# A change to a kernel

A Trainium2 kernel in Tile for eight cores. Each change is traced through the code before it is run; then its result is given, and at the end why.

## The inputs

From the reference program:

~~~python
kernel_name = 'mk_macaron_d1_jaxref_r8_591c04'
~~~

The reference program's inputs, by name, type and shape, before any split over the cores:

~~~text
L0_attn_x: bfloat16 [4, 512, 128]
L0_attn_Wa: bfloat16 [128, 16]
L0_attn_ba: bfloat16 [16]
L0_attn_We: bfloat16 [128, 16]
L0_attn_be: bfloat16 [16]
L0_attn_Wi: bfloat16 [128, 128]
L0_attn_Wo: bfloat16 [128, 128]
L0_attn_Wv: bfloat16 [128, 128]
L0_attn_Wout: bfloat16 [128, 128]
L0_attn_chi: bfloat16 [16]
L0_attn_beta_p: bfloat16 [16]
L0_attn_iv_p: bfloat16 [16]
L0_attn_ov_p: bfloat16 [16]
L0_ffn_gate_w: bfloat16 [128, 8]
L0_ffn_Wg: bfloat16 [8, 128, 256]
L0_ffn_Wu: bfloat16 [8, 128, 256]
L0_ffn_Wd: bfloat16 [8, 256, 128]
~~~

## The kernel

This version passes the check below.

~~~python
import ml_dtypes
import numpy as np
import concourse.bass as bass
import concourse.tile as tile
from concourse import mybir
from concourse.libnrt import (
    PhysicalAddress,
    get_dma_mask_from_physical,
    logical_to_physical_core_id,
    TRN2_NUM_CORES_PER_NODE as NODE,
)
BF = mybir.dt.bfloat16
F16 = mybir.dt.float16
F32 = mybir.dt.float32
ALU = mybir.AluOpType
AF = mybir.ActivationFunctionType
AX = mybir.AxisListType.X
BF_NP = ml_dtypes.bfloat16
N_ROUNDS = 5
FAN = 17
SAFE = 64.0
def input_shard_spec():
    return {"L0_attn_x": (("core_a", "core_b"), None, None)}
def _consts():
    p = np.arange(128)
    c32 = np.zeros((128, 128 + 8 + 8 * N_ROUNDS), np.float32)
    c32[:, :128] = np.eye(128)
    for r in range(N_ROUNDS):
        step = float(FAN) ** -(r + 1)
        c32[:, 128 + r] = -(p % 16 + 1) * step
        c32[p, 136 + 8 * r + p // 16] = step
    c16 = np.zeros((128, 4, 128), np.float16)
    c16[:, 0] = np.eye(128)
    c16[:, 1] = (p[:, None] // 16 == p[None, :] // 16)
    for g in range(4):
        c16[p, 3, 16 * g + 4 * g + p // 32] = 1.0
    for j in p:
        c16[j, 2, j ^ 4] = -1.0 if j % 8 < 4 else 1.0
    return c32, c16
def kernel(tc, ins, outs):
    nc = tc.nc
    out = outs[0]
    V, S, T, G = nc.vector, nc.scalar, nc.tensor, nc.gpsimd
    ET = mybir.EngineType
    def route(arm, rank):
        node = arm.logical - arm.logical % 8
        pd = logical_to_physical_core_id((node + rank) % NODE, arm.node_id_4, trn_type="TRN2")
        pa = PhysicalAddress.from_phys(pd, node_id=arm.node_id_4)
        return pa, get_dma_mask_from_physical(arm.pa.phys, pd)
    def peer_send(cc, dst, src, sem):
        n = None
        for arm in tc.SwitchCoreId([ET.Pool], n=4 * NODE):
            pa, mask = route(arm, arm.logical % 8 ^ 1)
            k = bin(mask).count("1")
            assert n in (None, k)
            n = k
            cc.remote_dma(dst, src, remote_sem=sem, pid=pa.pnc, routing_id=pa.rid, dma_engine_mask=mask)
        cc.wait_inc(sem, n, acquire=[dst])
    c32_np, c16_np = _consts()
    c32_d = nc.inline_tensor(c32_np, name="c32")
    c16_d = nc.inline_tensor(c16_np, name="c16")
    idb_d = nc.inline_tensor(np.eye(128).astype(BF_NP), name="idb")
    with (
        tc.sbuf_pool(name="const", bufs=1) as cp,
        tc.sbuf_pool(name="work", bufs=1) as wp,
        tc.sbuf_pool(name="rot", bufs=3) as rp,
        tc.psum_pool(name="psA", bufs=2) as pA,
        tc.psum_pool(name="psB", bufs=1) as pB,
        tc.psum_pool(name="psM", bufs=2) as pM,
    ):
        wrm = cp.tile([128, 512], BF, name="wrm")
        V.memset(wrm[:], 0.0)
        xb = cp.tile([128, 4, 128], BF, name="xb")
        for arm in tc.SwitchCoreId([ET.SP], n=4 * NODE):
            for k in range(2):
                hf = arm.logical % 2 ^ k
                nc.sync.dma_start(
                    out=xb[:, 2 * k : 2 * k + 2],
                    in_=ins["L0_attn_x"][0, 256 * hf : 256 * hf + 256].rearrange("(p c) d -> p c d", c=2))
        idb = cp.tile([128, 128], BF, name="idb")
        nc.scalar.dma_start(out=idb[:], in_=idb_d[:, :])
        gwb = cp.tile([128, 8], BF, name="gwb")
        nc.scalar.dma_start(out=gwb[:], in_=ins["L0_ffn_gate_w"][:, :])
        c32 = cp.tile([128, 136 + 8 * N_ROUNDS], F32, name="c32s")
        nc.scalar.dma_start(out=c32[:], in_=c32_d[:, :])
        c16 = cp.tile([128, 4, 128], F16, name="c16s")
        nc.scalar.dma_start(out=c16[:], in_=c16_d[:, :, :])
        S.preload_act_table_set("natural_log_exp_and_others")
        wg = cp.tile([128, 8, 256], BF, name="wg")
        wu = cp.tile([128, 8, 256], BF, name="wu")
        wd = cp.tile([128, 8, 2, 128], BF, name="wd")
        def load_experts(q):
            es = slice(4 * q, 4 * q + 4)
            nc.sync.dma_start(out=wg[:, es], in_=ins["L0_ffn_Wg"][es].rearrange("e d i -> d e i"))
            nc.sync.dma_start(out=wu[:, es], in_=ins["L0_ffn_Wu"][es].rearrange("e d i -> d e i"))
            nc.sync.dma_start(out=wd[:, es], in_=ins["L0_ffn_Wd"][es].rearrange("e (p h) d -> p e h d", h=2))
        load_experts(0)
        prm = cp.tile([128, 4], BF, name="prm")
        for i, nm in enumerate(["L0_attn_beta_p", "L0_attn_iv_p", "L0_attn_ov_p", "L0_attn_chi"]):
            src = ins[nm][:].unsqueeze(1).unsqueeze(2).to_broadcast([16, 8, 1])
            nc.sync.dma_start(out=prm[:, i : i + 1], in_=src)
        load_experts(1)
        wqk = cp.tile([128, 2, 128], BF, name="wqk")
        nc.sync.dma_start(out=wqk[:, 0], in_=ins["L0_attn_Wi"][:, :])
        nc.sync.dma_start(out=wqk[:, 1], in_=ins["L0_attn_Wo"][:, :])
        wv = cp.tile([128, 160], BF, name="wv")
        nc.sync.dma_start(out=wv[:, 0:128], in_=ins["L0_attn_Wv"][:, :])
        nc.sync.dma_start(out=wv[:, 128:144], in_=ins["L0_attn_We"][:, :])
        nc.sync.dma_start(out=wv[:, 144:160], in_=ins["L0_attn_Wa"][:, :])
        wo = cp.tile([128, 128], BF, name="wo")
        nc.sync.dma_start(out=wo[:], in_=ins["L0_attn_Wout"][:, :])
        brow = cp.tile([1, 160], BF, name="brow")
        G.memset(brow[:], 0.0)
        nc.sync.dma_start(out=brow[:, 128:144], in_=ins["L0_attn_be"][:].unsqueeze(0))
        nc.sync.dma_start(out=brow[:, 144:160], in_=ins["L0_attn_ba"][:].unsqueeze(0))
        id32 = c32[:, 0:128]
        ones32 = cp.tile([128, 128], F32, name="ones32")
        G.memset(ones32[:], 1.0)
        id16 = c16[:, 0]
        blk = c16[:, 1]
        gw = cp.tile([128, 8], F32, name="gw")
        onesrow = cp.tile([1, 128], BF, name="onesrow")
        G.memset(onesrow[:], 1.0)
        eps = cp.tile([128, 1], F32, name="eps")
        G.memset(eps[:], 1e-5)
        wqkz = cp.tile([128, 2, 16, 32], BF, name="wqkz")
        G.memset(wqkz[:], 0.0)
        va = [wp.tile([128, 2, 16, 10], F16, name=f"va{i}") for i in range(2)]
        for i in range(2):
            G.memset(va[i][:, :, :, 9:10], 1.0)
        affo = wp.tile([128, 2, 8], F32, name="affo")
        xTo = wp.tile([128, 256], F16, name="xTo")
        gath = wp.tile([128, 8, 256], BF, name="gath")
        V.memzero(gath[:])
        with tc.collective(
            replica_groups=[list(range(8))],
            shared_outs=[affo[:], xTo[:], gath[:]],
            sems=4,
        ) as cc, tc.manual_schedule(engines={ET.PE, ET.Activation, ET.DVE, ET.Pool}):
            wps = pM.tile([128, 512], F32, name="m", tag="m")
            for _ in range(4):
                T.matmul(wps[:], lhsT=wrm[:, 0:128], rhs=wrm[:], start=True, stop=True)
            def rstd(rs, mv):
                S.activation(out=rs, in_=mv, func=AF.Ln, bias=eps[:])
                S.activation(out=rs, in_=rs, func=AF.Exp, scale=-0.5)
            def center_gate():
                V.tensor_copy(gw[:], gwb[:])
                ps = pM.tile([128, 512], F32, name="m", tag="m")
                T.matmul(ps[:, 0:8], lhsT=ones32[:], rhs=gw[:], start=True, stop=True)
                V.scalar_tensor_tensor(out=gw[:], in0=ps[:, 0:8], scalar=-1.0 / 128, in1=gw[:], op0=ALU.mult, op1=ALU.add)
            def ffn(x, nt, idx, nm, tail):
                full = nt == 4
                st = wp.tile([128, nt, 6], F32, name="st" + nm)
                mv = wp.tile([128, nt, 2], F32, name="mv" + nm)
                rs = wp.tile([128, nt], F32, name="rs" + nm)
                x32 = wp.tile([128, nt, 128], F32, name="x32" + nm)
                raw = pM.tile([128, nt, 128], x.dtype, name="m", tag="m")
                for t in range(nt):
                    T.transpose(raw[:, t], x[:, t], idx)
                for t in range(nt):
                    V.bn_stats(st[:, t], x[:, t])
                for t in range(nt):
                    V.bn_aggr(mv[:, t], st[:, t])
                if full:
                    center_gate()
                S.copy(x32[:], raw[:])
                rstd(rs[:], mv[:, :, 1])
                lg = pM.tile([128, 512], F32, name="m", tag="m")
                lgv = lg[:, 0 : 8 * nt].rearrange("p (t e) -> p t e", e=8)
                for t in range(nt):
                    T.matmul(lgv[:, t], lhsT=x32[:, t], rhs=gw[:], start=True, stop=True)
                mx = wp.tile([128, nt], F32, name="mx" + nm)
                z = wp.tile([128, nt, 8], F32, name="z" + nm)
                aff = wp.tile([128, nt, 8], F32, name="aff" + nm)
                den = wp.tile([128, nt], F32, name="den" + nm)
                bc = lambda a: a.unsqueeze(2).to_broadcast([128, nt, 8])
                V.tensor_reduce(out=mx[:], in_=lgv, op=ALU.max, axis=AX)
                V.tensor_tensor(out=z[:], in0=lgv, in1=bc(mx[:]), op=ALU.subtract)
                V.tensor_tensor(out=z[:], in0=z[:], in1=bc(rs[:]), op=ALU.mult)
                S.activation(out=aff[:], in_=z[:], func=AF.Exp)
                if full:
                    sigmoids()
                S.preload_act_table(AF.Silu)
                xn = wp.tile([128, 2, 128], F16, name="xn" + nm)
                xps = pM.tile([128, 2, 128], F16, name="m", tag="m")
                V.tensor_scalar(out=xn[:, 0], in0=x[:, 0], scalar1=mv[:, 0, 0:1], scalar2=rs[:, 0:1],
                                op0=ALU.subtract, op1=ALU.mult)
                T.transpose(xps[:, 0], xn[:, 0], id16)
                V.tensor_reduce(out=den[:], in_=aff[:], op=ALU.add, axis=AX)
                V.reciprocal(den[:], den[:])
                rep = wp.tile([128, 4, 8, 16], F32, name="rep" + nm)
                if full:
                    V.tensor_tensor(out=rep[:], in0=aff[:].unsqueeze(3).to_broadcast([128, 4, 8, 16]),
                                    in1=den[:].unsqueeze(2).unsqueeze(3).to_broadcast([128, 4, 8, 16]), op=ALU.mult)
                    V.tensor_tensor(out=aff[:], in0=aff[:], in1=bc(den[:]), op=ALU.mult)
                else:
                    V.tensor_tensor(out=aff[:], in0=aff[:], in1=bc(den[:]), op=ALU.mult)
                    V.tensor_copy(rep[:, 0:2], aff[:].unsqueeze(3).to_broadcast([128, 2, 8, 16]))
                at = pB.tile([128, 4, 128], F32, name="at", tag="at")
                def aff_T(t):
                    T.transpose(at[:, t], rep[:, t].rearrange("p e j -> p (e j)"), id32)
                if not full:
                    peer_send(cc, affo[:], aff[:], cc.sems[2])
                V.tensor_scalar(out=xn[:, 1], in0=x[:, 1], scalar1=mv[:, 1, 0:1], scalar2=rs[:, 1:2],
                                op0=ALU.subtract, op1=ALU.mult)
                T.transpose(xps[:, 1], xn[:, 1], id16)
                for t in range(nt):
                    aff_T(t)
                x16 = wp.tile([128, 2, 128], F16, name="x16" + nm)
                V.tensor_copy(x16[:], xps[:])
                y = wp.tile([128, 2, 128, 4], F16, name="y" + nm)
                yw = wp.tile([128, 2, 128, 8], F16, name="yw" + nm)
                gus, yps, hs, sls = {}, {}, {}, {}
                def pe_gu(e):
                    if e > 7:
                        return
                    gus[e] = gu = pA.tile([128, 2, 2, 256], F32, name="a", tag="a")
                    for k, w in enumerate((wg, wu)):
                        for hf in range(2):
                            T.matmul(gu[:, k, hf], lhsT=w[:, e, hf::2], rhs=x16[:].rearrange("p t n -> p (t n)"),
                                     start=True, stop=True)
                def silu(e):
                    if e > 7:
                        return
                    sls[e] = rp.tile([128, 2, 256], F16, name="sl")
                    S.activation(out=sls[e][:], in_=gus[e][:, 0], func=AF.Silu)
                def back(e):
                    hs[e] = rp.tile([128, 2, 256], F16, name="h")
                    V.tensor_tensor(out=hs[e][:], in0=sls[e][:], in1=gus[e][:, 1], op=ALU.mult)
                    if e % 2 == 0:
                        yps[e // 2] = pB.tile([128, 2, 2, 128], F32, name="yp", tag="y")
                    for t in range(2):
                        for hf in range(2):
                            T.matmul(yps[e // 2][:, e % 2, t], lhsT=hs[e][:, hf, t * 128 : (t + 1) * 128], rhs=wd[:, e, hf],
                                     start=(hf == 0), stop=(hf == 1))
                    pe_gu(e + 2)
                def y_out(q):
                    S.copy(y[:, :, :, 2 * q : 2 * q + 2].rearrange("p t d e -> p e t d"), yps[q][:])
                def y_weigh(q):
                    for t in range(2):
                        V.tensor_tensor(out=yw[:, t, :, 2 * q : 2 * q + 2].rearrange("p d e -> p e d"), in0=yps[q][:, :, t],
                                        in1=w16[:, t, 2 * q : 2 * q + 2].unsqueeze(2).to_broadcast([128, 2, 128]),
                                        op=ALU.mult)
                lo = wp.tile([128, N_ROUNDS], F32, name="lo" + nm)
                thr = wp.tile([128, N_ROUNDS], F32, name="thr" + nm)
                bas = wp.tile([128, N_ROUNDS], F32, name="bas" + nm)
                cnt = wp.tile([128, N_ROUNDS], F32, name="cnt" + nm)
                ind = wp.tile([128, N_ROUNDS], F32, name="ind" + nm)
                ind16 = wp.tile([128, N_ROUNDS], F16, name="ind16" + nm)
                junk = wp.tile([128, 512], BF, name="junk" + nm)
                G.memset(lo[:, 0:1], 0.0)
                njv = lambda r: c32[:, 128 + r : 129 + r]
                G.tensor_tensor(out=bas[:, 0:1], in0=lo[:, 0:1], in1=njv(1), op=ALU.add)
                def count(r):
                    th = njv(0) if r == 0 else thr[:, r : r + 1]
                    S.activation(out=junk[:], in_=at[:], func=AF.Sign, bias=th, accum_out=cnt[:, r : r + 1])
                tb = pM.tile([128, 512], F32, name="m", tag="m")
                def update(r):
                    last = r + 1 == N_ROUNDS
                    if not last:
                        V.tensor_scalar(out=ind16[:, r : r + 1], in0=cnt[:, r : r + 1], scalar1=-257.0, scalar2=None, op0=ALU.is_ge)
                        jp = pM.tile([128, 512], F32, name="m", tag="m")
                        T.matmul(jp[:, 0:1], lhsT=blk, rhs=ind16[:, r : r + 1], start=True, stop=True)
                    V.tensor_scalar(out=ind[:, r : r + 1], in0=cnt[:, r : r + 1], scalar1=-257.0, scalar2=None, op0=ALU.is_ge)
                    T.matmul(tb[:, 0:8], lhsT=ind[:, r : r + 1].to_broadcast([128, 128]),
                             rhs=c32[:, 136 + 8 * r : 144 + 8 * r], start=(r == 0), stop=last)
                    if not last:
                        step = -(float(FAN) ** -(r + 1))
                        V.scalar_tensor_tensor(out=thr[:, r + 1 : r + 2], in0=jp[:, 0:1], scalar=step,
                                               in1=bas[:, r : r + 1], op0=ALU.mult, op1=ALU.add)
                        V.scalar_tensor_tensor(out=lo[:, r + 1 : r + 2], in0=jp[:, 0:1], scalar=step,
                                               in1=lo[:, r : r + 1], op0=ALU.mult, op1=ALU.add)
                        if r + 2 < N_ROUNDS:
                            V.tensor_tensor(out=bas[:, r + 1 : r + 2], in0=lo[:, r + 1 : r + 2], in1=njv(r + 2), op=ALU.add)
                w = wp.tile([128, 2, 8], F32, name="w" + nm)
                w16 = wp.tile([128, 2, 8], F16, name="w16" + nm)
                def weights():
                    V.tensor_tensor(out=w[:], in0=aff[:, 0:2], in1=tb[:, 0:8].unsqueeze(1).to_broadcast([128, 2, 8]), op=ALU.is_ge)
                    V.tensor_tensor(out=w16[:], in0=w[:], in1=aff[:, 0:2], op=ALU.mult)
                pe_gu(0)
                pe_gu(1)
                silu(0)
                k = 0
                if not full:
                    back(0)
                    silu(1)
                    back(1)
                    silu(2)
                    k = 2
                    V.tensor_copy(rep[:, 2:4], affo[:].unsqueeze(3).to_broadcast([128, 2, 8, 16]))
                    for t in range(2):
                        aff_T(2 + t)
                    y_out(0)
                count(0)
                for r in range(N_ROUNDS - 1):
                    update(r)
                    silu(k + 1)
                    count(r + 1)
                    back(k)
                    if k % 2 == 1 and k < 4:
                        y_out(k // 2)
                    k += 1
                update(N_ROUNDS - 1)
                weights()
                if k == 6:
                    y_weigh(2)
                while k < 8:
                    silu(k + 1)
                    back(k)
                    if k % 2 == 1:
                        y_weigh(k // 2)
                    k += 1
                    if k == 7:
                        tail()
                        for t in range(2):
                            V.tensor_tensor(out=yw[:, t, :, 0:4], in0=y[:, t],
                                            in1=w16[:, t, 0:4].unsqueeze(1).to_broadcast([128, 128, 4]), op=ALU.mult)
                acc = pM.tile([128, 2, 128], F32, name="m", tag="m")
                for t in range(2):
                    for e in range(8):
                        T.matmul(acc[:, t], lhsT=id16, rhs=yw[:, t, :, e], start=(e == 0), stop=(e == 7))
                return acc
            sg = cp.tile([128, 4], F32, name="sgp")
            gain = cp.tile([128, 1], F32, name="gain")
            ang = cp.tile([128, 2], F32, name="ang")
            cs = cp.tile([128, 2], F32, name="cs")
            rot = cp.tile([128, 2, 128], F16, name="rotm")
            def sigmoids():
                S.activation(out=sg[:, 0:3], in_=prm[:, 0:3], func=AF.Exp, scale=-1.0)
                S.activation(out=sg[:, 3:4], in_=prm[:, 3:4], func=AF.Exp, scale=-2.0)
            def rotation():
                V.tensor_scalar(out=sg[:], in0=sg[:], scalar1=1.0, scalar2=None, op0=ALU.add)
                V.reciprocal(sg[:], sg[:])
                G.tensor_scalar(out=ang[:, 0:1], in0=sg[:, 0:1], scalar1=-float(np.pi), scalar2=float(np.pi / 2),
                                op0=ALU.mult, op1=ALU.add)
                G.tensor_scalar(out=ang[:, 1:2], in0=sg[:, 0:1], scalar1=float(np.pi), scalar2=None, op0=ALU.mult)
                S.activation(out=cs[:], in_=ang[:], func=AF.Sin)
                S.preload_act_table_set("natural_log_exp_and_others")
                G.tensor_scalar(out=sg[:, 3:4], in0=sg[:, 3:4], scalar1=2.0, scalar2=-1.0, op0=ALU.mult, op1=ALU.add)
                G.tensor_mul(gain[:], sg[:, 1:2], sg[:, 2:3])
                G.tensor_mul(gain[:], gain[:], sg[:, 3:4])
                G.tensor_scalar(out=cs[:], in0=cs[:], scalar1=gain[:], scalar2=None, op0=ALU.mult)
                G.tensor_scalar(out=rot[:, 0], in0=c16[:, 2], scalar1=cs[:, 1:2], scalar2=None, op0=ALU.mult)
                G.tensor_scalar(out=rot[:, 1], in0=id16, scalar1=cs[:, 0:1], scalar2=None, op0=ALU.mult)
            G.tensor_copy(wqkz[:, :, :, 0:8], wqk[:].rearrange("p a (h i) -> p a h i", i=8))
            acc = ffn(xb, 4, idb[:], "f1", rotation)
            x1 = wp.tile([128, 2, 128], F32, name="x1")
            st = wp.tile([128, 2, 6], F32, name="sta")
            mv = wp.tile([128, 2, 2], F32, name="mva")
            rs = wp.tile([128, 2], F32, name="rsa")
            xn = wp.tile([128, 2, 128], F16, name="xna")
            xTt = wp.tile([128, 2, 128], F16, name="xTt")
            xT = xTt[:].rearrange("p t n -> p (t n)")
            xps = pM.tile([128, 2, 128], F16, name="m", tag="m")
            for t in range(2):
                V.scalar_tensor_tensor(out=x1[:, t], in0=acc[:, t], scalar=0.5, in1=xb[:, t], op0=ALU.mult, op1=ALU.add)
                V.bn_stats(st[:, t], x1[:, t])
                V.bn_aggr(mv[:, t], st[:, t])
                rstd(rs[:, t : t + 1], mv[:, t, 1:2])
            for t in range(2):
                V.tensor_scalar(out=xn[:, t], in0=x1[:, t], scalar1=mv[:, t, 0:1], scalar2=rs[:, t : t + 1],
                                op0=ALU.subtract, op1=ALU.mult)
                T.transpose(xps[:, t], xn[:, t], id16)
            V.tensor_copy(xTt[:], xps[:])
            peer_send(cc, xTo[:], xT, cc.sems[1])
            qT = wp.tile([128, 4, 256], F16, name="qT")
            kT = [wp.tile([128, 4, 256], F16, name=f"kT{i}") for i in range(2)]
            apr = wp.tile([128, 2, 16], F32, name="apr")
            def project(dst, which, src, half, cpy):
                ps = pA.tile([128, 2, 256], F32, name="a", tag="a")
                for g in range(2):
                    T.matmul(ps[:, g], lhsT=wqkz[:, which, 4 * (2 * half + g) : 4 * (2 * half + g) + 4].rearrange("p h i -> p (h i)"),
                             rhs=src, start=True, stop=True)
                cpy(dst[:, 2 * half : 2 * half + 2], ps[:])
            def values(i, src):
                n = 160 if i == 0 else 144
                ps = pM.tile([128, 512], F32, name="m", tag="m")
                pv = ps[:, 0 : 2 * n].rearrange("p (t n) -> p t n", n=n)
                for t in range(2):
                    T.matmul(pv[:, t], lhsT=src[:, t * 128 : (t + 1) * 128], rhs=wv[:, 0:n], start=True, stop=False)
                    T.matmul(pv[:, t], lhsT=onesrow[:], rhs=brow[:, 0:n], start=False, stop=True)
                ez = wp.tile([128, 2, n - 128], F32, name=f"ez{i}")
                S.activation(out=ez[:], in_=pv[:, :, 128:n], func=AF.Exp, scale=-1.0)
                V.tensor_scalar(out=ez[:], in0=ez[:], scalar1=1.0, scalar2=None, op0=ALU.add)
                ex = wp.tile([128, 2, 16], F32, name=f"ex{i}")
                V.reciprocal(ex[:], ez[:, :, 0:16])
                for t in range(2):
                    V.tensor_tensor(out=va[i][:, t, :, 0:8],
                                    in0=pv[:, t, 0:128].rearrange("p (h d) -> p h d", d=8),
                                    in1=ex[:, t].unsqueeze(2).to_broadcast([128, 16, 8]), op=ALU.mult)
                G.tensor_copy(va[i][:, :, :, 8], ex[:])
                if i == 0:
                    G.tensor_scalar(out=apr[:], in0=ez[:, :, 16:32], scalar1=1e-8, scalar2=None, op0=ALU.mult)
            project(qT, 0, xT, 0, V.tensor_copy)
            project(kT[0], 1, xT, 0, S.copy)
            av = pB.tile([128, 2, 16, 16], F32, name="av", tag="y")
            units = [(i, pr) for i in range(2) for pr in range(8)]
            sps = {}
            def scores(u):
                i, pr = units[u]
                sps[u] = sp = pA.tile([128, 2, 2, 256], F32, name="a", tag="a")
                for kt in range(2):
                    for z in range(2):
                        hd = 2 * pr + z
                        g, r = hd // 4, hd % 4
                        rows = slice(32 * r, 32 * r + 32)
                        T.matmul(sp[:, z, kt], lhsT=kT[i][rows, g, kt * 128 : (kt + 1) * 128], rhs=qT[rows, g],
                                 start=True, stop=True, tile_position=(32 * r, 0))
            def attend(u):
                i, pr = units[u]
                pe = rp.tile([128, 2, 2, 256], BF, name="pe")
                S.activation(out=pe[:], in_=sps[u][:], func=AF.Exp, scale=float(1.0 / np.sqrt(8.0)))
                return pe
            def weigh(u, pe):
                i, pr = units[u]
                for z in range(2):
                    hd = 2 * pr + z
                    for kt in range(2):
                        for qt in range(2):
                            T.matmul(av[:, qt, hd, 0:10], lhsT=pe[:, z, kt, qt * 128 : (qt + 1) * 128],
                                     rhs=va[i][:, kt, hd], start=(u == 0 and z == kt == qt == 0), stop=True,
                                     skip_group_check=True)
            sq = wp.tile([128, 3, 4, 256], F16, name="sq")
            nm = wp.tile([16, 3], F32, name="nm")
            bad = wp.tile([16, 1], F32, name="bad")
            badi = wp.tile([1, 1], mybir.dt.int32, name="badi")
            def norms(k, src):
                V.tensor_tensor(out=sq[:, k], in0=src[:], in1=src[:], op=ALU.mult)
                ps = pM.tile([128, 512], F32, name="m", tag="m")
                for g in range(4):
                    T.matmul(ps[0:16, 0:256], lhsT=c16[:, 3, 16 * g : 16 * g + 16], rhs=sq[:, k, g],
                             start=(g == 0), stop=(g == 3))
                V.tensor_reduce(out=nm[:, k : k + 1], in_=ps[0:16, 0:256], op=ALU.max, axis=AX)
            def range_flag():
                V.tensor_tensor(out=nm[:, 1:2], in0=nm[:, 1:2], in1=nm[:, 2:3], op=ALU.max)
                V.tensor_tensor(out=nm[:, 0:1], in0=nm[:, 0:1], in1=nm[:, 1:2], op=ALU.mult)
                V.tensor_scalar(out=bad[:], in0=nm[:, 0:1], scalar1=8.0 * SAFE * SAFE, scalar2=None, op0=ALU.is_le)
                V.tensor_scalar(out=bad[:], in0=bad[:], scalar1=-1.0, scalar2=1.0, op0=ALU.mult, op1=ALU.add)
                ps = pM.tile([128, 512], F32, name="m", tag="m")
                T.matmul(ps[0:1, 0:1], lhsT=bad[:], rhs=ones32[0:16, 0:1],
                         start=True, stop=True)
                V.tensor_copy(badi[:], ps[0:1, 0:1])
            def attend_with_max(av):
                sc = float(1.0 / np.sqrt(8.0))
                for hd in range(16):
                    g, r = hd // 4, hd % 4
                    rows = slice(32 * r, 32 * r + 32)
                    for qt in range(2):
                        sp = pA.tile([128, 2, 256], F32, name="s2", tag="a")
                        for i in range(2):
                            T.matmul(sp[:, i], lhsT=qT[rows, g, qt * 128 : (qt + 1) * 128], rhs=kT[i][rows, g],
                                     start=True, stop=True, tile_position=(32 * r, 0))
                        mx = rp.tile([128, 1], F32, name="mx")
                        V.tensor_reduce(out=mx[:], in_=sp[:], op=ALU.max, axis=mybir.AxisListType.XY, negate=True)
                        V.tensor_scalar(out=mx[:], in0=mx[:], scalar1=sc, scalar2=None, op0=ALU.mult)
                        pq = rp.tile([128, 2, 256], F16, name="pq")
                        S.activation(out=pq[:], in_=sp[:], func=AF.Exp, scale=sc, bias=mx[:])
                        tp = pM.tile([128, 4, 128], F16, name="m2", tag="m")
                        for k in range(4):
                            T.transpose(tp[:, k], pq[:, k // 2, (k % 2) * 128 : (k % 2) * 128 + 128], id16)
                        pk = rp.tile([128, 4, 128], F16, name="pk")
                        V.tensor_copy(pk[:], tp[:])
                        for k in range(4):
                            T.matmul(av[:, qt, hd, 0:10], lhsT=pk[:, k], rhs=va[k // 2][:, k % 2, hd],
                                     start=(hd == qt == k == 0), stop=True, skip_group_check=True)
            def fold_wout():
                V.tensor_tensor(out=rot[:, 0], in0=rot[:, 0], in1=rot[:, 1], op=ALU.add)
                wop = pM.tile([128, 512], F32, name="m", tag="m")
                T.matmul(wop[:, 0:128], lhsT=rot[:, 0], rhs=wo[:], start=True, stop=True)
                V.tensor_copy(woutp[:], wop[:, 0:128])
            woutp = cp.tile([128, 128], F16, name="woutp")
            scores(0)
            project(qT, 0, xT, 1, V.tensor_copy)
            project(kT[0], 1, xT, 1, V.tensor_copy)
            values(0, xT)
            for u in range(16):
                pe = attend(u)
                if u == 0:
                    scores(1)
                    scores(2)
                if u == 2:
                    project(kT[1], 1, xTo[:], 0, V.tensor_copy)
                if u == 3:
                    project(kT[1], 1, xTo[:], 1, V.tensor_copy)
                if u == 4:
                    values(1, xTo)
                if u + 3 < 16 and u > 0:
                    pass
                if 0 < u < 14:
                    scores(u + 2)
                weigh(u, pe)
                if u == 6:
                    norms(0, qT)
                if u == 7:
                    norms(1, kT[0])
                if u == 8:
                    norms(2, kT[1])
                    range_flag()
                if u == 9:
                    fold_wout()
            flag = nc.values_load(badi[:], engines=[ET.PE, ET.Activation, ET.DVE], min_val=0, max_val=16)
            with tc.If(flag > 0, preferred_fallthrough_block=False):
                attend_with_max(av)
            dn = wp.tile([128, 2, 16], F32, name="dn")
            V.tensor_tensor(out=dn[:], in0=apr[:], in1=av[:, :, :, 9], op=ALU.mult)
            V.tensor_tensor(out=dn[:], in0=dn[:], in1=av[:, :, :, 8], op=ALU.add)
            V.reciprocal(dn[:], dn[:])
            o = wp.tile([128, 2, 16, 8], F16, name="o")
            oTp = pM.tile([128, 256], F16, name="m2", tag="m")
            oT = wp.tile([128, 256], F16, name="oT")
            ao = pM.tile([128, 512], F32, name="m", tag="m")
            x2 = wp.tile([128, 2, 128], F32, name="x2")
            for t in range(2):
                V.tensor_tensor(out=o[:, t], in0=av[:, t, :, 0:8], in1=dn[:, t].unsqueeze(2).to_broadcast([128, 16, 8]),
                                op=ALU.mult)
                T.transpose(oTp[:, t * 128 : (t + 1) * 128], o[:, t].rearrange("p h d -> p (h d)"), id16)
            V.tensor_copy(oT[:], oTp[:])
            for t in range(2):
                T.matmul(ao[:, t * 128 : (t + 1) * 128], lhsT=oT[:, t * 128 : (t + 1) * 128], rhs=woutp[:], start=True, stop=True)
                V.tensor_tensor(out=x2[:, t], in0=ao[:, t * 128 : (t + 1) * 128], in1=x1[:, t], op=ALU.add)
            acc = ffn(x2, 2, id32, "f2", lambda: None)
            xf = wp.tile([128, 256], BF, name="xf")
            for t in range(2):
                V.scalar_tensor_tensor(out=xf[:, t * 128 : (t + 1) * 128], in0=acc[:, t], scalar=0.5, in1=x2[:, t],
                                       op0=ALU.mult, op1=ALU.add)
            n_eng = 8
            for arm in tc.SwitchCoreId([ET.Pool], n=4 * NODE):
                me = arm.logical % 8
                if me == 0:
                    G.tensor_copy(gath[:, 0], xf[:])
                    cc.wait_inc(cc.sems[3], 7 * n_eng, acquire=[gath[:]])
                else:
                    pa, mask = route(arm, 0)
                    eng = [i for i in range(16) if mask >> i & 1][:n_eng]
                    assert len(eng) == n_eng
                    cc.remote_dma(gath[:, me], xf[:], remote_sem=cc.sems[3], pid=pa.pnc, routing_id=pa.rid,
                                  dma_engine_mask=sum(1 << i for i in eng))
        for q, eng in ((0, nc.sync), (1, nc.scalar)):
            eng.dma_start(
                out=out[2 * q : 2 * q + 2].rearrange("b (h p c) d -> p (b h) (c d)", h=2, c=2),
                in_=gath[:, 4 * q : 4 * q + 4],
            )
~~~

## The check

Each version is built for the chip and then run in the instruction-level simulator with its race detector on. The run must end, and the outputs must be finite and agree with the reference within bounds. A version can fail by a data race, a semaphore race, a deadlock, NaN or inf, wrong values, a read of memory that it has not written, or a refusal by the build. The simulator fills memory that was never written with NaN and refuses most reads of bytes that still belong to an earlier tile. Tile gives a tile its slot at its first write; tiles of one tag take their slots in the order in which the code first writes them, while other ready work may be reordered; a deadlock over slots is found when the kernel is built. The race detector takes semaphore waits and drains, with what follows from them, as order. Queue order serves between TensorE's matmuls and transposes, except in the row-tile case below; on another engine it does not order a compute instruction's write after an earlier compute instruction's read, whatever the distance. It also counts as data races, when nothing orders them, two engines on one PSUM bank and 32-partition quadrant, reads included; two matmuls from different row tiles of one tiling mode into one bank and quadrant; and two Pool instructions in which different Q7 cores both read or both write the same 16 partitions, the cores being counted from each operand's start partition. A wait on an engine's compute instruction covers its earlier compute instructions. Most reads of SBUF or PSUM bytes last written under another tensor's name are refused, padding included.

## Change 1, to the kernel above

~~~diff
--- before.py
+++ after.py
@@ -71,21 +71,21 @@
         wrm = cp.tile([128, 512], BF, name="wrm")
         V.memset(wrm[:], 0.0)
         xb = cp.tile([128, 4, 128], BF, name="xb")
-        for arm in tc.SwitchCoreId([ET.SP], n=4 * NODE):
-            for k in range(2):
+        S.preload_act_table_set("natural_log_exp_and_others")
+        idb = cp.tile([128, 128], BF, name="idb")
+        nc.scalar.dma_start(out=idb[:], in_=idb_d[:, :])
+        for arm in tc.SwitchCoreId([ET.SP, ET.Activation], n=4 * NODE):
+            for k, eng in ((0, nc.sync), (1, nc.scalar)):
                 hf = arm.logical % 2 ^ k
-                nc.sync.dma_start(
+                eng.dma_start(
                     out=xb[:, 2 * k : 2 * k + 2],
                     in_=ins["L0_attn_x"][0, 256 * hf : 256 * hf + 256].rearrange("(p c) d -> p c d", c=2))
-        idb = cp.tile([128, 128], BF, name="idb")
-        nc.scalar.dma_start(out=idb[:], in_=idb_d[:, :])
         gwb = cp.tile([128, 8], BF, name="gwb")
-        nc.scalar.dma_start(out=gwb[:], in_=ins["L0_ffn_gate_w"][:, :])
+        nc.sync.dma_start(out=gwb[:], in_=ins["L0_ffn_gate_w"][:, :])
         c32 = cp.tile([128, 136 + 8 * N_ROUNDS], F32, name="c32s")
         nc.scalar.dma_start(out=c32[:], in_=c32_d[:, :])
         c16 = cp.tile([128, 4, 128], F16, name="c16s")
         nc.scalar.dma_start(out=c16[:], in_=c16_d[:, :, :])
-        S.preload_act_table_set("natural_log_exp_and_others")
         wg = cp.tile([128, 8, 256], BF, name="wg")
         wu = cp.tile([128, 8, 256], BF, name="wu")
         wd = cp.tile([128, 8, 2, 128], BF, name="wd")
@@ -114,8 +114,10 @@
         nc.sync.dma_start(out=brow[:, 128:144], in_=ins["L0_attn_be"][:].unsqueeze(0))
         nc.sync.dma_start(out=brow[:, 144:160], in_=ins["L0_attn_ba"][:].unsqueeze(0))
         id32 = c32[:, 0:128]
-        ones32 = cp.tile([128, 128], F32, name="ones32")
+        ones32 = cp.tile([16, 1], F32, name="ones32")
         G.memset(ones32[:], 1.0)
+        onesb = cp.tile([128, 128], BF, name="onesb")
+        G.memset(onesb[:], 1.0)
         id16 = c16[:, 0]
         blk = c16[:, 1]
         gw = cp.tile([128, 8], F32, name="gw")
@@ -137,38 +139,56 @@
             shared_outs=[affo[:], xTo[:], gath[:]],
             sems=4,
         ) as cc, tc.manual_schedule(engines={ET.PE, ET.Activation, ET.DVE, ET.Pool}):
-            wps = pM.tile([128, 512], F32, name="m", tag="m")
-            for _ in range(4):
-                T.matmul(wps[:], lhsT=wrm[:, 0:128], rhs=wrm[:], start=True, stop=True)
+            def warm(n, cols=256):
+                wps = pB.tile([128, 512], F32, name="wps", tag="at")
+                for _ in range(n):
+                    T.matmul(wps[:, 0:cols], lhsT=wrm[:, 0:128], rhs=wrm[:, 0:cols], start=True, stop=True)
+            warm(4, 512)
             def rstd(rs, mv):
                 S.activation(out=rs, in_=mv, func=AF.Ln, bias=eps[:])
                 S.activation(out=rs, in_=rs, func=AF.Exp, scale=-0.5)
+            gws = cp.tile([128, 3, 8], BF, name="gws")
+            gwr = cp.tile([128, 8], F32, name="gwr")
             def center_gate():
                 V.tensor_copy(gw[:], gwb[:])
                 ps = pM.tile([128, 512], F32, name="m", tag="m")
-                T.matmul(ps[:, 0:8], lhsT=ones32[:], rhs=gw[:], start=True, stop=True)
+                T.matmul(ps[:, 0:8], lhsT=onesb[:], rhs=gwb[:], start=True, stop=True)
                 V.scalar_tensor_tensor(out=gw[:], in0=ps[:, 0:8], scalar=-1.0 / 128, in1=gw[:], op0=ALU.mult, op1=ALU.add)
+                V.tensor_copy(gws[:, 0], gw[:])
+                V.tensor_tensor(out=gwr[:], in0=gw[:], in1=gws[:, 0], op=ALU.subtract)
+                V.tensor_copy(gws[:, 1], gwr[:])
+                V.tensor_tensor(out=gws[:, 2], in0=gwr[:], in1=gws[:, 1], op=ALU.subtract)
             def ffn(x, nt, idx, nm, tail):
                 full = nt == 4
                 st = wp.tile([128, nt, 6], F32, name="st" + nm)
                 mv = wp.tile([128, nt, 2], F32, name="mv" + nm)
                 rs = wp.tile([128, nt], F32, name="rs" + nm)
-                x32 = wp.tile([128, nt, 128], F32, name="x32" + nm)
+                xt = wp.tile([128, nt, 128], x.dtype, name="xt" + nm)
                 raw = pM.tile([128, nt, 128], x.dtype, name="m", tag="m")
                 for t in range(nt):
                     T.transpose(raw[:, t], x[:, t], idx)
                 for t in range(nt):
                     V.bn_stats(st[:, t], x[:, t])
+                S.copy(xt[:], raw[:])
+                if full:
+                    center_gate()
                 for t in range(nt):
                     V.bn_aggr(mv[:, t], st[:, t])
+                rstd(rs[:], mv[:, :, 1])
+                warm(3)
+                lg = pM.tile([128, 512], F32, name="m", tag="m")
+                lgw = 24 if full else 8
+                for t in range(nt):
+                    T.matmul(lg[:, lgw * t : lgw * t + lgw], lhsT=xt[:, t],
+                             rhs=gws[:].rearrange("p c e -> p (c e)") if full else gw[:], start=True, stop=True)
+                warm(3)
                 if full:
-                    center_gate()
-                S.copy(x32[:], raw[:])
-                rstd(rs[:], mv[:, :, 1])
-                lg = pM.tile([128, 512], F32, name="m", tag="m")
-                lgv = lg[:, 0 : 8 * nt].rearrange("p (t e) -> p t e", e=8)
-                for t in range(nt):
-                    T.matmul(lgv[:, t], lhsT=x32[:, t], rhs=gw[:], start=True, stop=True)
+                    ls = wp.tile([128, nt, 8], F32, name="ls" + nm)
+                    V.tensor_reduce(out=ls[:], in_=lg[:, 0 : 24 * nt].rearrange("p (t c e) -> p t e c", c=3, e=8),
+                                    op=ALU.add, axis=AX)
+                    lgv = ls[:]
+                else:
+                    lgv = lg[:, 0 : 8 * nt].rearrange("p (t e) -> p t e", e=8)
                 mx = wp.tile([128, nt], F32, name="mx" + nm)
                 z = wp.tile([128, nt, 8], F32, name="z" + nm)
                 aff = wp.tile([128, nt, 8], F32, name="aff" + nm)
@@ -186,6 +206,9 @@
                 V.tensor_scalar(out=xn[:, 0], in0=x[:, 0], scalar1=mv[:, 0, 0:1], scalar2=rs[:, 0:1],
                                 op0=ALU.subtract, op1=ALU.mult)
                 T.transpose(xps[:, 0], xn[:, 0], id16)
+                V.tensor_scalar(out=xn[:, 1], in0=x[:, 1], scalar1=mv[:, 1, 0:1], scalar2=rs[:, 1:2],
+                                op0=ALU.subtract, op1=ALU.mult)
+                T.transpose(xps[:, 1], xn[:, 1], id16)
                 V.tensor_reduce(out=den[:], in_=aff[:], op=ALU.add, axis=AX)
                 V.reciprocal(den[:], den[:])
                 rep = wp.tile([128, 4, 8, 16], F32, name="rep" + nm)
@@ -201,9 +224,6 @@
                     T.transpose(at[:, t], rep[:, t].rearrange("p e j -> p (e j)"), id32)
                 if not full:
                     peer_send(cc, affo[:], aff[:], cc.sems[2])
-                V.tensor_scalar(out=xn[:, 1], in0=x[:, 1], scalar1=mv[:, 1, 0:1], scalar2=rs[:, 1:2],
-                                op0=ALU.subtract, op1=ALU.mult)
-                T.transpose(xps[:, 1], xn[:, 1], id16)
                 for t in range(nt):
                     aff_T(t)
                 x16 = wp.tile([128, 2, 128], F16, name="x16" + nm)
@@ -212,7 +232,7 @@
                 yw = wp.tile([128, 2, 128, 8], F16, name="yw" + nm)
                 gus, yps, hs, sls = {}, {}, {}, {}
                 def pe_gu(e):
-                    if e > 7:
+                    if e > 7 or e in gus:
                         return
                     gus[e] = gu = pA.tile([128, 2, 2, 256], F32, name="a", tag="a")
                     for k, w in enumerate((wg, wu)):
@@ -224,16 +244,18 @@
                         return
                     sls[e] = rp.tile([128, 2, 256], F16, name="sl")
                     S.activation(out=sls[e][:], in_=gus[e][:, 0], func=AF.Silu)
-                def back(e):
+                def mul_h(e):
                     hs[e] = rp.tile([128, 2, 256], F16, name="h")
                     V.tensor_tensor(out=hs[e][:], in0=sls[e][:], in1=gus[e][:, 1], op=ALU.mult)
+                def pe_y(e):
+                    if e < 0:
+                        return
                     if e % 2 == 0:
                         yps[e // 2] = pB.tile([128, 2, 2, 128], F32, name="yp", tag="y")
                     for t in range(2):
                         for hf in range(2):
                             T.matmul(yps[e // 2][:, e % 2, t], lhsT=hs[e][:, hf, t * 128 : (t + 1) * 128], rhs=wd[:, e, hf],
                                      start=(hf == 0), stop=(hf == 1))
-                    pe_gu(e + 2)
                 def y_out(q):
                     S.copy(y[:, :, :, 2 * q : 2 * q + 2].rearrange("p t d e -> p e t d"), yps[q][:])
                 def y_weigh(q):
@@ -277,44 +299,45 @@
                 def weights():
                     V.tensor_tensor(out=w[:], in0=aff[:, 0:2], in1=tb[:, 0:8].unsqueeze(1).to_broadcast([128, 2, 8]), op=ALU.is_ge)
                     V.tensor_tensor(out=w16[:], in0=w[:], in1=aff[:, 0:2], op=ALU.mult)
+                def step(k):
+                    pe_y(k - 1)
+                    pe_gu(k + 1)
+                    silu(k + 1)
+                    if k - 1 in (1, 3):
+                        y_out((k - 2) // 2)
+                    mul_h(k)
+                    if k - 1 == 5:
+                        y_weigh(2)
                 pe_gu(0)
-                pe_gu(1)
                 silu(0)
                 k = 0
-                if not full:
-                    back(0)
-                    silu(1)
-                    back(1)
-                    silu(2)
+                if full:
+                    pe_gu(1)
+                else:
+                    step(0)
+                    step(1)
                     k = 2
                     V.tensor_copy(rep[:, 2:4], affo[:].unsqueeze(3).to_broadcast([128, 2, 8, 16]))
                     for t in range(2):
                         aff_T(2 + t)
-                    y_out(0)
                 count(0)
-                for r in range(N_ROUNDS - 1):
+                for r in range(N_ROUNDS):
                     update(r)
-                    silu(k + 1)
-                    count(r + 1)
-                    back(k)
-                    if k % 2 == 1 and k < 4:
-                        y_out(k // 2)
+                    if r == N_ROUNDS - 1:
+                        weights()
+                    else:
+                        count(r + 1)
+                    step(k)
                     k += 1
-                update(N_ROUNDS - 1)
-                weights()
-                if k == 6:
-                    y_weigh(2)
                 while k < 8:
-                    silu(k + 1)
-                    back(k)
-                    if k % 2 == 1:
-                        y_weigh(k // 2)
+                    step(k)
                     k += 1
-                    if k == 7:
-                        tail()
-                        for t in range(2):
-                            V.tensor_tensor(out=yw[:, t, :, 0:4], in0=y[:, t],
-                                            in1=w16[:, t, 0:4].unsqueeze(1).to_broadcast([128, 128, 4]), op=ALU.mult)
+                pe_y(7)
+                tail()
+                for t in range(2):
+                    V.tensor_tensor(out=yw[:, t, :, 0:4], in0=y[:, t],
+                                    in1=w16[:, t, 0:4].unsqueeze(1).to_broadcast([128, 128, 4]), op=ALU.mult)
+                y_weigh(3)
                 acc = pM.tile([128, 2, 128], F32, name="m", tag="m")
                 for t in range(2):
                     for e in range(8):
@@ -331,6 +354,7 @@
             def rotation():
                 V.tensor_scalar(out=sg[:], in0=sg[:], scalar1=1.0, scalar2=None, op0=ALU.add)
                 V.reciprocal(sg[:], sg[:])
+                G.tensor_copy(wqkz[:, :, :, 0:8], wqk[:].rearrange("p a (h i) -> p a h i", i=8))
                 G.tensor_scalar(out=ang[:, 0:1], in0=sg[:, 0:1], scalar1=-float(np.pi), scalar2=float(np.pi / 2),
                                 op0=ALU.mult, op1=ALU.add)
                 G.tensor_scalar(out=ang[:, 1:2], in0=sg[:, 0:1], scalar1=float(np.pi), scalar2=None, op0=ALU.mult)
@@ -342,7 +366,6 @@
                 G.tensor_scalar(out=cs[:], in0=cs[:], scalar1=gain[:], scalar2=None, op0=ALU.mult)
                 G.tensor_scalar(out=rot[:, 0], in0=c16[:, 2], scalar1=cs[:, 1:2], scalar2=None, op0=ALU.mult)
                 G.tensor_scalar(out=rot[:, 1], in0=id16, scalar1=cs[:, 0:1], scalar2=None, op0=ALU.mult)
-            G.tensor_copy(wqkz[:, :, :, 0:8], wqk[:].rearrange("p a (h i) -> p a h i", i=8))
             acc = ffn(xb, 4, idb[:], "f1", rotation)
             x1 = wp.tile([128, 2, 128], F32, name="x1")
             st = wp.tile([128, 2, 6], F32, name="sta")
@@ -437,7 +460,7 @@
                 V.tensor_scalar(out=bad[:], in0=nm[:, 0:1], scalar1=8.0 * SAFE * SAFE, scalar2=None, op0=ALU.is_le)
                 V.tensor_scalar(out=bad[:], in0=bad[:], scalar1=-1.0, scalar2=1.0, op0=ALU.mult, op1=ALU.add)
                 ps = pM.tile([128, 512], F32, name="m", tag="m")
-                T.matmul(ps[0:1, 0:1], lhsT=bad[:], rhs=ones32[0:16, 0:1],
+                T.matmul(ps[0:1, 0:1], lhsT=bad[:], rhs=ones32[:],
                          start=True, stop=True)
                 V.tensor_copy(badi[:], ps[0:1, 0:1])
             def attend_with_max(av):
~~~

### Trace

1. The diff, hunk by hunk.
 - Loads: table preload first; `idb` next; `xb` halves split over SP and Activation inside `SwitchCoreId([ET.SP, ET.Activation])`; `gwb` on sync.
 - Constants: `ones32` becomes [16,1] F32; `onesb` is a new [128,128] BF.
 - `warm` writes a `wps` tile in pB, tag "at". `gws` and `gwr` are new. `center_gate` uses bf16 operands and makes a three-way split.
 - `ffn` front: `xt` in x's dtype replaces `x32`; logits are 24 columns wide in f1, then reduced into `ls`; warm calls surround them; the second `xn` and its transpose move up.
 - Expert loop: `back` is split into `mul_h` and `pe_y`; a new `step(k)`; tags "a", "y", "sl", "h".
 - The tail moves after the loop; the `wqkz` copy moves into `rotation`; `range_flag` reads `ones32[:]`.

2. Loads. Are both halves of `xb` written on every core? On k=0, SP writes `xb[:, 0:2]` from half `arm.logical % 2`; on k=1, Activation writes `xb[:, 2:4]` from the other. Each arm holds both statements and each issuer is in the switch's list, so 2 + 2 = 4 rows per partition arrive. Sync and scalar are both HWDGE issuers. Tile tracks the writes for the later transposes. The contents are as before.

3. `ones32`. Who still reads it with 128 rows? `center_gate` now takes `lhsT=onesb[:]`, and `range_flag` takes `rhs=ones32[:]`, [16,1], against `bad` [16,1]. Contraction is 16 on both sides, both F32. `G.memset` fills each whole tile under its own name. Nothing else names `ones32`.

4. Gate arithmetic. The ones × `gwb` matmul sums the same bf16 values that `gw` was copied from, with fp32 accumulation, so the mean matches. Then `gws[:,0]` is bf16(gw), `gwr` the fp32 residue, `gws[:,1]` its bf16, `gws[:,2]` the rest. Three 8-bit significands hold about 24 bits, so the split loses almost nothing. In f1 `xt` is bf16 like `xb`; products accumulate in fp32. Is the layout right? Matmul t writes columns 24t..24t+23, ordered (c e); t=3 ends at column 95, inside one bank. The reduce view "p t e c" has shape [128,4,8,3] and sums c into `ls` [128,4,8] F32. Each group is one start=True matmul, so cleared bits in the bank harm no partial sum; the Trainium skill's PSUM page says first_mm clears bits, not data. In f2 `lgw=8`, with F32 `xt` and F32 `gw`. Legal and equal in value.

5. PSUM space and tag "at". pA: 2 × 4 KiB is 4 banks; pB: "at" 1 bank, "y" 1 bank; pM: 2 banks. That is 8. `wps` is 2 KiB, the same size as `at`. Does the single "at" slot lock up? First writes go `warm(4,512)`, `warm(3)`, `warm(3)`, then f1's `at`; all writers are TensorE, with no reader of `wps`. f2's first warm follows f1's `at`, whose last reader is `count(4)`, earlier on the Activation queue and needing nothing from f2. Then f2's `at` gets t=0,1 from `aff`, and t=2,3 from `affo`, before `count(0)`. All 512 columns are written under `at` before Sign reads them. The slot always comes free.

6. Tag "m", two slots. In f1 the order is raw, gate ps, lg, xps. lg needs raw freed: `S.copy(xt[:], raw[:])` does it. xps needs ps freed: the `scalar_tensor_tensor` does it, long before. Next comes jp for round 0, which is first written before `tb`: it needs lg, last read by the `ls` reduce; `tb` then needs xps, freed by `V.tensor_copy(x16...)`. Later jp's rotate in one slot while `tb` holds the other until `weights`. `acc` follows jp(3), which the `thr` and `lo` updates free. In f2 raw and lg follow oTp and ao; the `oT` copy and both `x2` adds precede them. No cycle.

7. Is a pA slot ever asked for too soon? f1: `pe_gu(0)`, `silu(0)`, `pe_gu(1)`. `step(0)`: `pe_y(-1)` returns; `pe_gu(1)` returns through `e in gus`; `silu(1)`; `mul_h(0)`. `step(1)`: `pe_y(0)`, then `pe_gu(2)` takes gus[0]'s slot, whose readers `silu(0)` and `mul_h(0)` are already issued. Middle, `step(4)`: `pe_y(3)`, `pe_gu(5)` after gus[3]'s readers, `silu(5)`, `y_out(1)`, `mul_h(4)`. Last, `step(7)`: `pe_y(6)`; experts 8 return; `mul_h(7)`. Afterwards comes `pe_y(7)`. f2 runs steps 0 and 1 first; `pe_gu(1)` comes from `step(0)`. Each consumer is issued after its producer.

8. Tag "y", one slot. yps[0] gets experts 0 and 1 in steps 1 and 2; `y_out(0)` runs in step 2 since k-1=1. yps[1] starts in step 3 and `y_out(1)` comes at k=4 with (4-2)//2=1. yps[2] starts in step 5, read by `y_weigh(2)` in step 6; yps[3] starts in step 7 and is read by `y_weigh(3)` after `pe_y(7)`. Each tile is read in full before the next one's first write.

9. Can `y_weigh(2)` meet an unwritten `w16`? f1: rounds 0–4 carry steps 0–4, and `weights()` precedes `step(4)`; step 6 is later. f2: rounds carry steps 2–6, and at r=4 `weights()` precedes `step(6)`, the very step that weighs. `yw` is filled at 4:6, 0:4 and 6:8 before `acc`. The name `step` assigned inside `update` is local to that function, so the helper survives.

10. Engine placement in the round loop. `count(r+1)` waits only on `update(r)`'s `thr`; `update(r+1)` on that count. `silu(k+1)` needs `pe_gu(k+1)`, which needs `mul_h(k-1)`, issued one step earlier on DVE. No queue waits on its own later work. Activation reads gu's first bank and DVE its second, so no shared bank there.

11. The moved front and tail. `rstd` follows `bn_aggr`; both `xn` rows follow `rs`. f2's `peer_send` still precedes the read of `affo`, its pairing unchanged. The `wqkz` copy follows its memset on Pool and precedes every `project`, since rotation runs inside f1. Rotation's Sin falls after all Silu calls, and its closing table preload precedes the `x1` rstd.

12. Weighing. The riskiest new access is f2's `y_weigh(2)` in `step(6)`, closed by `weights()` standing before `step(k)` at r = N_ROUNDS - 1; the shared "at" slot is next, closed by `count(4)`. The forecast is that the version passes; the residual risk lies in the two-engine switch around the `xb` loads.

Verdict before the run: it passes the check (chance of passing: 87 in 100).

### Result

The version passed the check.

## Why change 1 passed

A near version deadlocked:

~~~text
concourse.bass_interp.DeadlockException: Deadlock detected!
Tile yp_1331 (needed by I-1332, InstMatmult from kernel.py::257) is waiting for a slot of tag 'y' of pool 'psB' (bufs=1); all of that tag's slots are held by wps_1200.
If the tiles on a line above must be live at the same time, raise bufs= for their tag or give some of them another tag.
Core 0, ins I-1333, InstMatmult from kernel.py::257 deadlocked waiting for instruction I-1332, InstMatmult from kernel.py::257 to start in instruction I-1333
Core 0, ins I-1334, InstMatmult from kernel.py::257 deadlocked waiting for instruction I-1333, InstMatmult from kernel.py::257 to start in instruction I-1334
[cut]
~~~

From that version to this one:

~~~diff
--- before.py
+++ after.py
@@ -140,6 +140,6 @@
             sems=4,
         ) as cc, tc.manual_schedule(engines={ET.PE, ET.Activation, ET.DVE, ET.Pool}):
-            wps = pB.tile([128, 512], F32, name="wps", tag="y")
             def warm(n, cols=256):
+                wps = pB.tile([128, 512], F32, name="wps", tag="at")
                 for _ in range(n):
                     T.matmul(wps[:, 0:cols], lhsT=wrm[:, 0:128], rhs=wrm[:, 0:cols], start=True, stop=True)
~~~

The easiest place to break is `warm`, which takes a slot in a pool with `bufs=1`. It is called five times: once before `ffn`, twice in f1 and twice in f2. In this version the allocation `wps = pB.tile([128, 512], F32, name="wps", tag="at")` stands inside `warm`, so each call gets its own tile, finished after its own matmuls. Nothing reads it. f1's `at` can then take the slot. f2's first `warm(3)` takes it again after f1's last `count`, and f2's `at` follows.

The near version allocated one `wps` outside `warm` with `tag="y"`. All five calls shared that tile, so its last write lay in f2. The message says `yp_1331` waits for tag 'y' with "all of that tag's slots are held by wps_1200". That `yp` is likely f1's first, from `pe_y(0)`: it needs the slot before f2's `warm` can run, since `tc.manual_schedule` keeps TensorE's instructions in the written order. The message gives the slot rule and names the pair; that the late calls keep the tile live is read from the code. An outer `wps` under "at" would likely block f1's `at` the same way (not run), so the move into `warm` matters more than the tag.

Tag "y" is then left to `yp` and `av`, each read before the next first write.

On a chip. No chip run of this version is shown, and a pass in the simulator leaves that open.

The trace in hindsight. Step 5 decided it: it listed the warm calls as separate first writes on the "at" slot, saw that `wps` has no reader, and closed f2's call with `count(4)`. It did not say outright that the allocation inside `warm` is what makes them separate tiles, and step 12 ranked this slot second behind `y_weigh(2)`, though the near version broke on `wps`. Recounted, the banks are 4 for pA, 2 for pB and 2 for pM, which makes 8; the `y` order in step 8 also holds. The pass settles, for the simulator, the doubt over the two-engine `SwitchCoreId` around the `xb` loads. No step rested on left-out lines.

To carry over. When a helper that writes a scratch PSUM tile is called from several phases, check whether the tile is allocated per call or once outside; a tile allocated once keeps its slot until the last call, and with `bufs=1` any other tile of that tag first written in between deadlocks if the last call cannot run ahead of that write, as here, where `tc.manual_schedule` keeps TensorE in the written order.
